# A change to a kernel

A Trainium2 kernel in raw Bass. Each change is traced through the code before it is run; then its result is given, and at the end why.

## The inputs

From the reference program:

~~~python
kernel_name = 'mk_decoder_preln_d1_seqx_r4_866df9'
~~~

The reference program's inputs, by name, type and shape:

~~~text
x: float32 [16, 256, 256]
ctx_1024: float32 [16, 256, 256]
L0_attn_ln1_w: float32 [256]
L0_attn_Wq: float32 [256, 256]
L0_attn_Wk: float32 [256, 256]
L0_attn_Wv: float32 [256, 256]
L0_attn_rel_bias: float32 [32, 16]
L0_attn_scale: float32 [16]
L0_attn_Wo: float32 [256, 256]
L0_attn_ln2_w: float32 [256]
L0_attn_W1: float32 [256, 1024]
L0_attn_W2: float32 [1024, 256]
L0_xattn_Wq: float32 [256, 256]
L0_xattn_Wk: float32 [256, 256]
L0_xattn_Wv: float32 [256, 256]
L0_xattn_Wo: float32 [256, 256]
L0_xattn_lambda_param: float32 []
L0_xattn_ln1_g: float32 [256]
L0_xattn_ln1_b: float32 [256]
L0_xattn_ln2_g: float32 [256]
L0_xattn_ln2_b: float32 [256]
L0_xattn_ffn_w1: float32 [256, 1024]
L0_xattn_ffn_b1: float32 [1024]
L0_xattn_ffn_w2: float32 [1024, 256]
L0_xattn_ffn_b2: float32 [256]
L0_ffn_scale: float32 [256]
L0_ffn_centroids: float32 [8, 256]
L0_ffn_up_w: float32 [8, 256, 1024]
L0_ffn_down_w: float32 [8, 512, 256]
~~~

## The kernel

This version passes the check below. Parts that the changes do not touch are left out, as marked.

~~~python
from contextlib import ExitStack
import numpy as np
import concourse.bass as bass
import concourse.mybir as mybir
F32 = mybir.dt.float32
F32R = mybir.dt.float32r
F16 = mybir.dt.float16
BF16 = mybir.dt.bfloat16
I32 = mybir.dt.int32
U32 = mybir.dt.uint32
ALU = mybir.AluOpType
ACT = mybir.ActivationFunctionType
AX_X = mybir.AxisListType.X
P = 128
B, S, D = 16, 256, 256
T = S // P
C = D // P
H0, D0 = 16, 16
H1, D1 = 8, 32
HID = 1024
J = HID // P
E = 8
EH = 512
EJ = EH // P
BUCKETS = 32
NT = B * T
TILES_MAX = NT + E - 1
SHARED = 23040
QUARTERS = 4
ROUTE_IN_TILE = 25
ROUTE_EXPERTS = ROUTE_IN_TILE + QUARTERS + 3
ROUTE_ALL = ROUTE_EXPERTS + 6
RN_STEPS = 15
SCOLS = S + P + 1
GROUP = 4
TOP_BANKS = (3, 7)
COPIES = P // H0
NPA, NPB = 8, 6
def a_s(*heads):
    return ("score", "A", heads)
def b_s(*heads):
    return ("score", "B", heads)
PLAN = [a_s(0, 1), a_s(2, 3), ("lengths", "C", 0), ("out", "D", 0), ("out", "D", 1), ("rows", "C", 0)]
# ... lines 44 to 49 left out
    def add(banks, jobs):
        out.extend((job, banks[n % len(banks)]) for n, job in enumerate(jobs))
# ... lines 52 to 75 left out
UNSIGNALLED = ("A.o0", "A.o1", "B.o0", "B.o1")
BANKS, BANK_OF = {}, {}
# ... lines 78 to 80 left out
SPLIT = ("w11", "w01", "w02",)
SPLIT_FROM = 3
PHASES = [(0, 1, "P"), (1, 1, "PA"), (2, 1, "PAB"), (3, 1, "PABD"), (4, B - 4, "PABDC"), (B, 1, "ABDC"),
          (B + 1, 1, "BDC"), (B + 2, 1, "DC"), (B + 3, 1, "C")]
class Turn:
    def __init__(self, phase, k):
        self.first, self.count, self.stages = PHASES[phase]
        self.phase, self.k = phase, k
    def batch(self, stage):
        return self.k + (self.first - "PABDC".index(stage))
    def _before(self, job, counted):
        bank = [j for j in BANKS[BANK_OF[job]] if counted(j)]
        before = sum(n * sum(j[0] in st for j in bank) for _, n, st in PHASES[:self.phase])
        mine = [j for j in bank if j[0] in self.stages]
        return self.k * len(mine) + (before + mine.index(job))
    def used(self, job):
        return self._before(job, lambda j: True)
    def signalled(self, job):
        return self._before(job, lambda j: j not in UNSIGNALLED)
def build(nc, d):
    ctx = ExitStack()
    with ctx:
        _build(nc, d, ctx)
def _build(nc, d, ctx):
    def sem(name):
        return ctx.enter_context(nc.semaphore(name))
    def sbuf(stack, name, shape, dt=F32):
        return stack.enter_context(nc.sbuf_tensor(name, shape, dt))
    LONE = (mybir.EngineType.Pool, mybir.EngineType.SP)
    s_passed = {e: sem(f"waits_passed_{n}") for n, e in enumerate(LONE + (mybir.EngineType.DVE,))}
    def wait(eng, s, value, lone=False):
        if isinstance(value, int):
            if value > 0:
                eng.wait_ge(s, value)
            return
        eng.wait_ge(s, value)
        if lone or eng.engine in LONE:
            eng.sem_inc(s_passed[eng.engine], 1)
    toep = nc.dram_tensor("toep", (H0, P, 3 * P), F32, kind="Internal")
    rows_x = nc.dram_tensor("rows_x", (B * S, D), F32, kind="Internal")
    rows_skip = nc.dram_tensor("rows_skip", (B * S, D), F32, kind="Internal")
    hi_of = {name: nc.dram_tensor(f"rounded_{name}", (P, C * HID), F32, kind="Internal") for name in SPLIT}
    low_of = {name: nc.dram_tensor(f"low_{name}", (P, C * HID), F32, kind="Internal") for name in SPLIT}
    bank = [ctx.enter_context(nc.psum_tensor(f"bank{n}", [P, 512], F32)) for n in range(8)]
    bank_full = [sem(f"bank_full{n}") for n in range(8)]
    bank_free = [sem(f"bank_free{n}") for n in range(8)]
    def claim(pe, turn, job):
        wait(pe, bank_free[BANK_OF[job]], turn.used(job))
        return bank[BANK_OF[job]]
    def full(eng, turn, job):
        wait(eng, bank_full[BANK_OF[job]], turn.signalled(job) + 1)
        return bank[BANK_OF[job]]
    def taken(eng, turn, job, lone=False):
        wait(eng, bank_free[BANK_OF[job]], turn.used(job) + 1, lone)
    def f_sem(job):
        return bank_full[BANK_OF[job]]
    def e_sem(job):
        return bank_free[BANK_OF[job]]
    ident = sbuf(ctx, "ident", [P, P])
# ... lines 140 to 164 left out
        at = [0]
        def carve(name, shape, dt=F32):
            n = int(np.prod(shape[1:]))
            place[name] = at[0]
            words = n if dt not in (F16, BF16) else n // 2
            start = at[0]
            at[0] += -(-words // 8) * 8
            assert at[0] <= SHARED, f"{name} finds no room"
            view = shared[0:shape[0], start:start + words]
            if dt != F32:
                view = view.bitcast(dt)
            dims = "abcd"[:len(shape) - 1]
            return view.rearrange(f"p ({' '.join(dims)}) -> p {' '.join(dims)}", **dict(zip(dims, shape[1:])))
# ... lines 178 to 231 left out
    def doubles(stack, sizes, wanted):
        made, at = {}, 0
        for name, words in sizes:
            if name not in wanted:
                sbuf(stack, f"under_{name}", [P, words])
                continue
            alias, shape = wanted[name]
            made[alias] = sbuf(stack, alias, shape, F32R)
            if words > C * HID and name != "made0":
                sbuf(stack, f"above_{name}", [P, words - int(np.prod(shape[1:]))])
        return made
# ... lines 243 to 255 left out
    def in_a(name, shape, dt=F32):
        words = int(np.prod(shape[1:])) // (2 if dt == F16 else 1)
        in_pa.append((name, words))
        return sbuf(pa, name, shape, dt)
# ... lines 260 to 289 left out
    flat_h = a_hT[:].rearrange("p j s -> p (j s)")
    def flat(ap):
        return ap.rearrange("p a b -> p (a b)")
    s_hi, s_low = (sem(n) for n in ("weights_rounded_aside", "weights_low_parts_made"))
# ... lines 294 to 302 left out
    PER_BATCH = {
# ... lines 304 to 312 left out
    sig = {name: sem(name) for name in PER_BATCH}
    def after(eng, name, batch, n=None, lone=False):
        per = PER_BATCH[name]
        wait(eng, sig[name], batch * per + (per if n is None else n), lone)
    s_toep, s_tp, s_bd, s_bmax, s_eb, s_cent, s_lam, s_pe_setup, s_sc = map(sem, (
        "toeplitz_written", "toeplitz_read", "bias_by_distance", "bias_prefix_max", "eb_made",
        "centroid_norms", "lambda_chain", "pe_setup", "qscale_made"))
    def bc(ap, n):
        return ap.unsqueeze(len(ap.shape)).to_broadcast(list(ap.shape) + [n])
    def over_t(ap):
        return ap.unsqueeze(1).to_broadcast([P, T, D])
    def tok(t):
        return slice(t * P, (t + 1) * P)
    block = ctx.enter_context(nc.Block())
    ctx.enter_context(nc.allow_non_contiguous_dma(reason="a few vectors laid over partitions, once"))
    def w_view(ap):
        return ap.rearrange("(c p) n -> p c n", p=P)
    def on_all(ap):
        return ap.rearrange("(o n) -> o n", o=1).to_broadcast([P, ap.shape[0]])
    bias_loads = [(onehot, d["bucket_onehot"]), (relb[:], d["L0_attn_rel_bias"])]
# ... lines 333 to 356 left out
    BIAS_LOADED, ALL_LOADED, QK_LOADED, V_LOADED, A_LOADED, LATER_LOADED = (
        16 * len(loads) for loads in (bias_loads, setup_loads, qk_loads, v_loads, a_loads, later_loads))
    CONSTS = 9
# ... lines 360 to 362 left out
    def of_batch(tiles, b):
        one = tiles[b:b + 1] if isinstance(b, int) else tiles[bass.ds(b, 1)]
        return one.rearrange("o p t n -> (o p) t n")
    def each(eng, body, skip=0):
        for phase, (_, count, _) in list(enumerate(PHASES))[skip:]:
            if count == 1:
                body(Turn(phase, 0))
            else:
                with eng.Fori(0, count) as k:
                    body(Turn(phase, k))
# ... lines 373 to 386 left out
    down = sbuf(ctx, "down", [P, E, EJ, D])
    p3 = carver()
    m_row = p3("m_row", [P, 2, 2, 1], U32)
    m_token = p3("m_token", [P, 2, 1], U32)
    m_in = p3("m_in", [P, 2, D])
    m_skip = p3("m_skip", [P, 2, D])
    m_xT = p3("m_xT", [P, 2, C, P])
    m_sg = p3("m_sg", [P, 2, EH])
    m_h = p3("m_h", [P, 2, EH])
    m_hT = p3("m_hT", [P, 2, EJ, P])
    m_out = p3("m_out", [P, 2, D])
# ... lines 398 to 421 left out
    tri = p3("tri", [P, P])
    ones_nt = p3("ones_nt", [P, NT])
    s_iota, s_numbered = sem("iotas_made"), sem("one_hot_numbered")
    BY_TILE = {"m_loaded": 16, "m_skip": 16, "m_row": 1, "m_x": 1, "m_xT": 1, "m_up": 1, "m_silu": 1,
               "m_h": 1, "m_ht": 1, "m_hT": 1, "m_down": 1, "m_out": 1, "m_stored": 16}
    mig = [{name: sem(f"{name}{u}") for name in BY_TILE} for u in range(2)]
    def after_tile(eng, name, k, u, n=1):
        wait(eng, mig[u][name], (k + n) * BY_TILE[name])
    def phase1_over(eng):
        after(eng, "c_expert", B - 1)
        after(eng, "c_rows", B - 1)
        after(eng, "c_stored", B - 1)
    PAIRS = (TILES_MAX - 1) // 2
    H_BANK, DOWN_BANK = (6, 2), (7, 4)
    def tile_steps(eng, body):
        body(0, 2, 2, 2)
        with eng.Fori(0, PAIRS - 3) as k:
            body(k + 1, 2, 2, 2)
        body(PAIRS - 2, 2, 2, TILES_MAX - 2 * PAIRS)
        body(PAIRS - 1, 2, TILES_MAX - 2 * PAIRS, 0)
        if TILES_MAX > 2 * PAIRS:
            body(PAIRS, 1, 0, 0)
    @block.sync
    def _(sp):
        for dst, src in bias_loads:
            sp.dma_start(dst, src).then_inc(s_bias, 16)
        sp.dma_start(x_in[:], of_batch(x_tiles, 0)).then_inc(sig["a_loaded"], 16)
        for dst, src in setup_loads:
            sp.dma_start(dst, src).then_inc(s_setup_dma, 16)
        for dst, src in qk_loads:
            sp.dma_start(dst, src).then_inc(s_qk, 16)
        sp.wait_ge(s_bd, 2)
        by_row = toep.ap().rearrange("h (g i) m -> (h g) i m", g=COPIES)
        sp.dma_start(by_row, bd.unsqueeze(1).to_broadcast([P, P // COPIES, 3 * P])).then_inc(s_toep, 16)
        sp.wait_ge(s_toep, 16)
        for half, loaded in enumerate((s_tp, s_tp2)):
            for t in range(T):
                shifted = bass.AP(tensor=toep, offset=half * 8 * 3 * P * P + P + (T - 1 - t) * P,
                                  ap=[[3 * P - 1, P], [3 * P * P, 8], [1, P]])
                sp.dma_start(eb[:, 8 * half:8 * half + 8, tok(t)], shifted).then_inc(loaded, 16)
        for dst, src in a_loads:
            sp.dma_start(dst, src).then_inc(s_a_loaded, 16)
        for dst, src in later_loads:
            sp.dma_start(dst, src).then_inc(s_later, 16)
        def load_experts():
            after(sp, "b_xl", B - 1)
            for e in range(E):
                sp.dma_start(up[:, e], w_view(d["L0_ffn_up_w"][e])).then_inc(s_wmoe, 16)
                sp.dma_start(down[:, e], w_view(d["L0_ffn_down_w"][e])).then_inc(s_wmoe, 16)
        def turn(it):
            if it.first == B + 1:
                load_experts()
            if it.first == SPLIT_FROM:
# ... lines 475 to 477 left out
                for name in SPLIT:
                    sp.dma_start(flat(weight_hi[name][:]).bitcast(F32), hi_of[name].ap()).then_inc(s_round[name], 16)
            if "P" in it.stages and it.first > 0:
                b = it.batch("P")
# ... lines 482 to 488 left out
            if it.first == SPLIT_FROM - 1:
                for n, name in enumerate(SPLIT):
                    sp.wait_ge(s_hi, n + 1)
                    sp.dma_start(hi_of[name].ap(), made_low[n % 2].bitcast(F32)).then_inc(s_hi_out[name], 16)
                    sp.wait_ge(s_low, n + 1)
                    sp.dma_start(low_of[name].ap(), made_low[n % 2].bitcast(F32)).then_inc(s_low_out[name], 16)
            if "A" in it.stages and it.first >= SPLIT_FROM:
                full(sp, it, f"A.s{H0 - 1}")
                sp.dma_start(flat(w01_low[:]).bitcast(F32), low_of["w01"].ap()).then_inc(s_low_in["w01"], 16)
                after(sp, "a_p_used", it.batch("A"))
                sp.dma_start(flat(w02_low[:]).bitcast(F32), low_of["w02"].ap()).then_inc(s_low_in["w02"], 16)
            if "B" in it.stages:
                after(sp, "b_p_used", it.batch("B"))
                if it.first == SPLIT_FROM - 1:
                    sp.wait_ge(s_low_out["w11"], 16)
                sp.dma_start(flat(w11_low[:]).bitcast(F32), low_of["w11"].ap()).then_inc(s_low_in["w11"], 16)
            if "C" in it.stages:
                b = it.batch("C")
# ... lines 507 to 511 left out
    def _(act):
        copy = nc.scalar.copy
# ... lines 514 to 517 left out
        def copy_tops(rounds):
            for n in rounds:
                act.wait_ge(s_top_full, n + 1)
                pair = bias_max[n // 4][:, 2 * (n % 4):2 * (n % 4) + 2]
                copy(pair, bank[TOP_BANKS[n % 2]][:].rearrange("p (h s) -> p h s", s=S)).then_inc(s_top, 1)
        copy_tops(range(4))
        def bias_exp():
            for q in range(H0 // GROUP):
                act.wait_ge(s_eb, 2 * q + 2)
                part = eb[:, GROUP * q:GROUP * q + GROUP, 0:S + P]
                nc.scalar.activation(part, part, ACT.Exp).then_inc(s_exp, 1)
        def round_aside(which):
            for n in which:
                if n == 0:
                    act.wait_ge(s_w, 4 * C + 3)
                if n == 2:
                    act.wait_ge(s_low_out[SPLIT[0]], 16)
                copy(made_low[n % 2], flat(weight[SPLIT[n]][:])).then_inc(s_hi, 1)
        def evacuate(it, job, dst, view=None):
            src = full(act, it, job)[:]
            copy(dst, src if view is None else view(src)).then_inc(e_sem(job), 1)
        def turn(it):
            A, Bb, Dd, Cc = (st in it.stages for st in "ABDC")
            a, b, dd, c = (it.batch(st) for st in "ABDC")
            def scaled_rows():
                after(act, "c_norms", c)
                for t in range(T):
                    after(act, "c_xs", c, t + 1)
                    nc.scalar.activation(c_rows[:, t, 0:D], c_rows[:, t, 0:D], ACT.Copy, scale=c_sc[:, 6, t:t + 1]
                                         ).then_inc(sig["c_rows"], 1)
# ... lines 548 to 551 left out
            if Dd:
                copy(flat(d_qT_hi[:]), full(act, it, "D.q")[:]).then_inc(sig["d_qhi"], 1)
            if A:
                for t in range(T):
# ... lines 556 to 560 left out
            def high(job, dst):
                ps = full(act, it, job)
                copy(dst[:].rearrange("p c s -> p (c s)"), ps[:]).then_inc(sig["b_hi"], 1)
            if Bb:
                high("B.k", b_kh)
                evacuate(it, "B.x", b_xT[:].rearrange("p c s -> p (c s)"))
            def hidden(n):
                ps = full(act, it, f"D.h{n}")
                nc.scalar.activation(b_hT[:, 2 * n], ps[:, 0:S], ACT.Relu, bias=b11[:, 2 * n:2 * n + 1])
                nc.scalar.activation(b_hT[:, 2 * n + 1], ps[:, S:], ACT.Relu,
                                     bias=b11[:, 2 * n + 1:2 * n + 2]).then_inc(e_sem(f"D.h{n}"), 1)
# ... lines 572 to 594 left out
            if A:
                if not isinstance(a, int) or a > 0:
                    after(act, "b_mv", a - 1)
                copy(x_keep[:], x_in[:]).then_inc(sig["a_kept"], 1)
                if it.first == 1:
                    bias_exp()
# ... lines 601 to 637 left out
            if Bb:
                if Dd:
                    after(act, "x1_kept2", dd)
                copy(x1_keep[:], x1[:]).then_inc(sig["x1_kept"], 1)
            if Cc:
                for t in range(T):
# ... lines 644 to 647 left out
            if A and it.first >= SPLIT_FROM:
                copy(flat(a_zT_hi[:]), full(act, it, "A.z")[:]).then_inc(sig["a_zhi"], 1)
            elif A:
                evacuate(it, "A.z", a_xnT[:].rearrange("p c s -> p (c s)"))
# ... lines 652 to 666 left out
                if A:
                    taken(act, it, "A.z")
                    after(act, "a_xy", a)
                for t in range(T):
                    nc.scalar.activation(a_xl[:, t], x_in[:, t], ACT.Identity, scale=a_sc[:, 1, t:t + 1],
                                         bias=a_sc[:, 7, t:t + 1]).then_inc(sig["a_xl"], 1)
        each(act, turn)
        act.wait_ge(s_iota, 8)
        act.wait_ge(s_route, ROUTE_IN_TILE)
        nc.scalar.activation(number[:, :, 1], in_tile[:], ACT.Copy, scale=io_p[:, 0:1]).then_inc(s_numbered, 1)
        def transposed(k, u):
            after_tile(act, "m_x", k, u)
            copy(m_xT[:, u].rearrange("p c s -> p (c s)"), bank[u][:, 0:C * P]).then_inc(mig[u]["m_xT"], 1)
        def step(k, n, nxt, nxt2):
            for u in range(n):
                after_tile(act, "m_up", k, u)
                nc.scalar.activation(m_sg[:, u], bank[3 + 2 * u][:], ACT.Silu).then_inc(mig[u]["m_silu"], 1)
                after_tile(act, "m_ht", k, u)
                copy(m_hT[:, u].rearrange("p j s -> p (j s)"), bank[H_BANK[u]][:]).then_inc(mig[u]["m_hT"], 1)
            for u in range(nxt):
                transposed(k + 1, u)
        transposed(0, 0)
        transposed(0, 1)
        tile_steps(act, step)
    @block.gpsimd
    def _(pool):
        done = [0]
        def const(ins):
            ins.then_inc(s_const, 1)
            done[0] += 1
        const(pool.memset(ident[:], 0.0))
        const(pool.memset(ident16[:], 0.0))
        const(pool.memset(ones[:], 1.0))
# ... lines 700 to 721 left out
        def power(out, in_, name):
            pool.tensor_tensor(out, in_, mhalf[:, 0:out.shape[-1]], ALU.pow).then_inc(sig[name], 1)
# ... lines 724 to 748 left out
        def layer(mv, rs, name, batch, eps):
            pool.tensor_scalar(rs[:, 0], mv[:, :, 1], eps, None, ALU.add).then_inc(sig[name], 1)
            after(pool, name, batch, 1)
            power(rs[:, 1], rs[:, 0], name)
# ... lines 753 to 803 left out
        for io, pattern, base, by_partition in (
                (io_e, [[1, E]], 0, 0), (io_t, [[P, NT]], 0, 0), (io_i, [[1, TILES_MAX]], 0, 0), (io_n, [[1, NT]], 0, 0),
                (io_r, [[1, P]], 0, 0), (io_p, [[1, 1]], 1, 1)):
            pool.iota(io[:], pattern=pattern, base=base, channel_multiplier=by_partition,
                      allow_small_or_imprecise_dtypes=True).then_inc(s_iota, 1)
        pool.memset(ones_nt[:], 1.0).then_inc(s_iota, 1)
        pool.affine_select(out=tri[:], in_=ones[:], compare_op=ALU.is_gt, fill=0.0, base=0, pattern=[[1, P]],
# ... lines 811 to 813 left out
        pool.tensor_tensor(number[:, :, 0], in_tile[:], io_n[:].unsqueeze(2).to_broadcast([P, NT, TILES_MAX]),
                           ALU.mult).then_inc(s_numbered, 1)
        def gather(dst, src, rows, name, u):
            pool.indirect_dma_start(out=dst[:, u], out_offset=None, in_=src.ap(),
                                    in_offset=bass.IndirectOffsetOnAxis(ap=rows, axis=0)
                                    ).then_inc(mig[u][name], 16)
        pool.wait_ge(s_route, ROUTE_ALL)
        for u in range(2):
            gather(m_in, rows_x, sorted_row[:, u:u + 1], "m_loaded", u)
        for u in range(2):
            gather(m_skip, rows_skip, sorted_row[:, u:u + 1], "m_skip", u)
        for u in range(2):
            after_tile(pool, "m_x", 0, u)
            gather(m_in, rows_x, sorted_row[:, 2 + u:3 + u], "m_loaded", u)
        def step(k, n, nxt, nxt2):
            for u in range(nxt2):
                after_tile(pool, "m_x", k + 1, u)
                after_tile(pool, "m_row", k, u)
                gather(m_in, rows_x, m_row[:, 0, u], "m_loaded", u)
            for u in range(n):
                after_tile(pool, "m_out", k, u)
                pool.indirect_dma_start(
                    out=d["out"], out_offset=bass.IndirectOffsetOnAxis(ap=m_token[:, u], axis=0),
                    in_=m_out[:, u], in_offset=None, bounds_check=B * S - 1, oob_is_err=False,
                ).then_inc(mig[u]["m_stored"], 16)
                if u < nxt:
                    gather(m_skip, rows_skip, m_row[:, 1, u], "m_skip", u)
        tile_steps(pool, step)
        for u in range(2):
            pool.wait_ge(mig[u]["m_stored"], 16 * ((TILES_MAX + 1 - u) // 2))
    @block.vector
    def _(dve):
        tt, ts = dve.tensor_tensor, dve.tensor_scalar
        def scale_rows(w, n, loaded, value):
            dve.wait_ge(loaded, value)
            for c in range(C):
                ts(w[:, c], w[:, c], ln0[:, n, c:c + 1], None, ALU.mult).then_inc(s_w, 1)
        def scale_b_weights():
            dve.wait_ge(s_later, LATER_LOADED)
            ts(w1q[:], w1q[:], float(D1) ** -0.5, None, ALU.mult).then_inc(s_w, 1)
            dve.wait_ge(s_lam, 4)
            ts(w1o[:], w1o[:], lam[:, 0:1], None, ALU.mult).then_inc(s_w, 1)
        def fold_gain():
            dve.wait_ge(s_fold, 1)
            tt(b11[:], bank[0][:, 0:J], b11[:], ALU.add).then_inc(s_w, 1)
            for c in range(C):
                ts(w11[:, c], w11[:, c], gain1[:, 0, c:c + 1], None, ALU.mult).then_inc(s_w, 1)
        def subtract_maxima():
            for q in range(H0 // GROUP):
                if q % 2 == 0:
                    dve.wait_ge((s_tp, s_tp2)[q // 2], 16 * T)
                dve.wait_ge(s_top, 2 * q + 2)
                heads = slice(GROUP * q, GROUP * q + GROUP)
                top = bias_max[q // 2][:, GROUP * (q % 2):GROUP * (q % 2) + GROUP]
                tt(eb[:, heads, S:S + P], eb[:, heads, P:S], top[:, :, 0:P], ALU.subtract).then_inc(s_eb, 1)
                dve.wait_ge(s_eb, 2 * q + 1)
                tt(eb[:, heads, 0:S], eb[:, heads, 0:S], top, ALU.subtract).then_inc(s_eb, 1)
        def low_parts(which):
            for n in which:
                dve.wait_ge(s_hi, n + 1)
                dve.wait_ge(s_hi_out[SPLIT[n]], 16)
                tt(made_low[n % 2], flat(weight[SPLIT[n]][:]), made_low[n % 2].bitcast(F32), ALU.subtract).then_inc(s_low, 1)
        def rest(it, job, dst, hi, name, n=None):
            ps = full(dve, it, job)
            first = SPLIT_FROM - 1 if name[0] == "a" else 0
            wait(dve, sig[name], (it.batch("D" if name == "d_qhi" else "A") - first) * PER_BATCH[name] + (n or 1))
            if n:
                ins = dve.scalar_tensor_tensor(flat(dst), ps[:], 0.0, flat(hi).bitcast(F32), ALU.max, ALU.subtract)
            else:
                ins = tt(flat(dst), ps[:], flat(hi).bitcast(F32), ALU.subtract)
            ins.then_inc(e_sem(job), 1)
        def rest_of_hidden(it, which):
            for n in which:
                part = slice(2 * n, 2 * n + 2)
                rest(it, f"A.h{n}", a_hT_low[:, part], a_hT_hi[:, part], "a_hhi", n + 1)
        def stats(x, st, mv, s_stats, s_mv, batch):
            for t in range(T):
                dve.bn_stats(st[:, t], x[:, t]).then_inc(sig[s_stats], 1)
            for t in range(T):
                after(dve, s_stats, batch, t + 1, lone=True)
                dve.bn_aggr(mv[:, t], st[:, t]).then_inc(sig[s_mv], 1)
        def shifted(out, x, mv, scale, name):
            for t in range(T):
                ts(out[:, t], x[:, t], mv[:, t, 0:1], scale[:, t:t + 1], ALU.subtract,
                   ALU.mult).then_inc(sig[name], 1)
# ... lines 899 to 924 left out
        def turn(it):
            A, Bb, Dd, Cc = (st in it.stages for st in "ABDC")
            a, b, dd, c = (it.batch(st) for st in "ABDC")
            def nearest():
                after(dve, "c_nx", c)
                for t in range(T):
                    ts(c_tmp[:, t], cnorm[:], c_nx[:, t:t + 1], None, ALU.add).then_inc(sig["c_tmp"], 1)
                after(dve, "c_tmp", c)
                ps = full(dve, it, "C.dist")
# ... lines 934 to 944 left out
            def low(job, n, lo, hi):
                after(dve, "b_hi", b, n)
                tt(lo[:].rearrange("p c s -> p (c s)"), bank[BANK_OF[job]][:],
                   hi[:].bitcast(F32).rearrange("p c s -> p (c s)"), ALU.subtract).then_inc(e_sem(job), 1)
            def inverse_lengths(a, between):
                x, xh, y, u, w = (a_nw[:, n] for n in range(5))
                step = [0]
                def link(ins, ready=True):
                    ins.then_inc(sig["a_rn"], 1)
                    step[0] += 1
                    if ready:
                        after(dve, "a_rn", a, step[0])
# ... lines 957 to 979 left out
            def low_k():
                if Bb:
                    low("B.k", 1, b_kl, b_kh)
# ... lines 983 to 986 left out
            def heads(t):
                ps = bank[BANK_OF[f"A.qk{t}"]]
                tt(a_hat[:, t].rearrange("p (h d) -> p h d", d=D0), ps[:].rearrange("p (h d) -> p h d", d=D0),
                   bc(a_rn[:, t], D0), ALU.mult).then_inc(e_sem(f"A.qk{t}"), 1)
# ... lines 991 to 997 left out
            def maxima(jobs):
                for n in jobs if Bb else ():
                    ps = full(dve, it, f"B.m{n}")
                    dve.tensor_reduce(b_nm[:, n // 4, :, n % 4, 0:1], ps[:].rearrange("p (m s) -> p m s", s=S), AX_X,
                                      ALU.max, negate=True).then_inc(e_sem(f"B.m{n}"), 1)
# ... lines 1003 to 1126 left out
        dve.wait_ge(s_lam, 1)
        ts(lam[:, 1:2], lam[:, 1:2], 1.0, None, ALU.add).then_inc(s_lam, 1)
        dve.wait_ge(s_lam, 2)
        dve.reciprocal(lam[:, 2:3], lam[:, 1:2]).then_inc(s_lam, 1)
        dve.wait_ge(s_lam, 3)
        ts(lam[:, 0:1], lam[:, 2:3], -1.0, 1.0, ALU.mult, ALU.add).then_inc(s_lam, 1)
        dve.wait_ge(s_pe_setup, 2)
        ts(cent_t[:].rearrange("p c e -> p (c e)"), bank[1][:, 0:C * E], 2.0, None, ALU.mult).then_inc(s_cent, 1)
        dve.wait_ge(s_cent, 1)
        tt(cent_sq[:], cent_t[:], cent_t[:], ALU.mult).then_inc(s_cent, 1)
        dve.wait_ge(s_pe_setup, 3)
        ts(cnorm[:], bank[2][:, 0:E], 0.25, None, ALU.mult).then_inc(s_cent, 1)
        dve.wait_ge(s_cent, 3)
        dve.wait_ge(s_sc, 2)
        dve.wait_ge(s_qk, QK_LOADED)
        for c in range(C):
            ts(w0qk[:, c], w0qk[:, c], ln0[:, 0, c:c + 1], None, ALU.mult).then_inc(s_w, 1)
        scale_rows(w0v, 0, s_v, V_LOADED)
        dve.wait_ge(s_const, CONSTS)
# ... lines 1146 to 1150 left out
        def chain(ins):
            ins.then_inc(s_route, 1)
            link[0] += 1
            dve.wait_ge(s_route, link[0])
        def over(ap, n, m):
            return ap.unsqueeze(1).to_broadcast([P, n, m])
        chain(tt(oh[:], bc(expert_of[:], E), over(io_e[:], NT, E), ALU.is_equal))
# ... lines 1158 to 1187 left out
        assert link[0] == ROUTE_EXPERTS
        dve.wait_ge(s_pp, 2)
        found = bank[2][:, 0:2 * TILES_MAX].rearrange("p (w i) -> p w i", w=2)
        chain(ts(r_id[:, 0], found[:, 1], 0.0, float(B * S + 1), ALU.is_equal, ALU.mult))
        chain(ts(r_id[:, 1], found[:, 0], float(P), -1.0, ALU.mult, ALU.add))
        chain(tt(r_id[:, 2], r_id[:, 0], found[:, 1], ALU.add))
        chain(tt(r_id[:, 2], r_id[:, 2], r_id[:, 1], ALU.add))
        chain(ts(r_id[:, 3], r_id[:, 2], float(B * S - 1), None, ALU.min))
        chain(dve.tensor_copy(sorted_row[:], r_id[:, 3]))
        assert link[0] == ROUTE_ALL
        def of_tile(which, i):
            return r_id[:, which, i:i + 1] if isinstance(i, int) else r_id[:, which, bass.ds(i, 1)]
        def step(k, n, nxt, nxt2):
            for u in range(n):
                after_tile(dve, "m_silu", k, u)
                tt(m_h[:, u], bank[2 + 2 * u][:], m_sg[:, u], ALU.mult).then_inc(mig[u]["m_h"], 1)
            for u in range(nxt2):
                after_tile(dve, "m_loaded", k + 1, u)
                ts(m_row[:, 0, u], of_tile(3, 2 * k + 4 + u), 1.0, None, ALU.mult).then_inc(mig[u]["m_row"], 1)
            for u in range(n):
                after_tile(dve, "m_stored", k, u, 0)
                ts(m_token[:, u], of_tile(2, 2 * k + u), 1.0, None, ALU.mult)
                after_tile(dve, "m_down", k, u)
                after_tile(dve, "m_skip", k, u)
                if u < nxt:
                    ts(m_row[:, 1, u], of_tile(3, 2 * k + 2 + u), 1.0, None, ALU.mult)
                tt(m_out[:, u], bank[DOWN_BANK[u]][:, 0:D], m_skip[:, u], ALU.add).then_inc(mig[u]["m_out"], 1)
        tile_steps(dve, step)
    @block.tensor
    def _(pe):
        mm = nc.tensor.matmul
        def product(out, lhsT, rhs, first=True, last=True, **kw):
            return mm(out, lhsT=lhsT, rhs=rhs, start=first, stop=last, **kw)
        pe.wait_ge(s_relb, 1)
        product(bank[0][:, 0:S], relb_rows.rearrange("b h g -> b (h g)"), onehot).then_inc(s_pe_setup, 1)
        pe.wait_ge(s_setup_dma, ALL_LOADED)
        pe.wait_ge(s_const, CONSTS)
        for c in range(C):
            ins = nc.tensor.transpose(bank[1][:, c * E:(c + 1) * E], cent[:, c * P:(c + 1) * P], ident[0:E, 0:E])
# ... lines 1227 to 1231 left out
        def spread_tops(rounds):
            for n in rounds:
                if n >= 2:
                    pe.wait_ge(s_top, n - 1)
                for h in (2 * n, 2 * n + 1):
                    row = ident[:, COPIES * h:COPIES * h + 1].to_broadcast([P, P])
                    ins = product(bank[TOP_BANKS[n % 2]][:, h % 2 * S:h % 2 * S + S], row, top_rows)
                ins.then_inc(s_top_full, 1)
# ... lines 1240 to 1243 left out
        def transposes(it, job, x):
            ps = claim(pe, it, job)
            for c in range(C):
                for t in range(T):
                    ins = nc.tensor.transpose(ps[:, c * S + t * P:c * S + (t + 1) * P], x[:, t, c * P:(c + 1) * P],
                                              ident[:])
            ins.then_inc(f_sem(job), 1)
        def rows_out(it, job, xT, w, of_tile=tok):
            ps = claim(pe, it, job)
            for t in range(T):
                for c in range(C):
                    ins = product(ps[:, t * D:(t + 1) * D], xT[:, c, of_tile(t)], w[:, c, :], c == 0, c == C - 1)
            ins.then_inc(f_sem(job), 1)
        def cols_out(it, job, xT, w, first_chunk):
            ps = claim(pe, it, job)
            for m in range(2):
                for c in range(C):
                    at = (first_chunk + m) * P
                    ins = product(ps[:, m * S:(m + 1) * S], w[:, c, at:at + P], xT[:, c, :], c == 0, c == C - 1)
            ins.then_inc(f_sem(job), 1)
# ... lines 1264 to 1277 left out
        def scores_a(it, heads):
            rows = {n: slice(64 * (n % 2), 64 * (n % 2) + 64) for n in heads}
            ps = {n: claim(pe, it, f"A.s{n}") for n in heads}
            for n in heads:
                product(ps[n][:, 0:S], a_kT[rows[n], n // 2, 0:P], a_qT[rows[n], n // 2, :])
            for n in heads:
                product(ps[n][:, S:SCOLS], a_kT[rows[n], n // 2, P:], a_qT[rows[n], n // 2, 0:SCOLS - S]
                        ).then_inc(f_sem(f"A.s{n}"), 1)
# ... lines 1286 to 1368 left out
            def rough(jobs):
                ps = {n: claim(pe, it, f"B.m{n}") for n in jobs}
                for m in range(C):
                    for n in jobs:
                        r = 32 * (n % 4)
                        ins = product(ps[n][:, m * S:(m + 1) * S], b_qh[r:r + 32, m, tok(n // 4)],
                                      b_kh[r:r + 32, m, :])
                        if m == C - 1:
                            ins.then_inc(f_sem(f"B.m{n}"), 1)
# ... lines 1378 to 1415 left out
            def out_eighth(n):
                if n == 0:
                    claim(pe, it, "D.out")
                t, ps = n // 4, bank[BANK_OF["D.out"]]
                for j in range(2 * (n % 4), 2 * (n % 4) + 2):
                    if t == 0 and j % 2 == 0:
                        taken(pe, it, f"D.h{j // 2}")
                    ins = product(ps[:, t * D:(t + 1) * D], b_hT[:, j, tok(t)], w12[:, j, :], j == 0, j == J - 1)
                if n == 7:
                    ins.then_inc(f_sem("D.out"), 1)
# ... lines 1426 to 1510 left out
        product(bank[0][:, 0:NT * E], tri[:], flat)
        product(bank[1][:, 0:NT * E], ones[:], flat).then_inc(s_pp, 1)
        pe.wait_ge(s_numbered, 2)
        for n in range(NT):
            if n % (NT // QUARTERS) == 0:
                pe.wait_ge(s_route, ROUTE_IN_TILE + 1 + n // (NT // QUARTERS))
            ins = product(bank[2][:, 0:2 * TILES_MAX], in_row[:, n], number[:, n].rearrange("p w i -> p (w i)"),
                          n == 0, n == NT - 1)
        ins.then_inc(s_pp, 1)
        pe.wait_ge(s_route, ROUTE_ALL)
        pe.wait_ge(s_wmoe, 16 * 2 * E)
        def transpose_in(k, u):
            after_tile(pe, "m_loaded", k, u)
            after_tile(pe, "m_xT", k, u, 0)
            for c in range(C):
                ins = nc.tensor.transpose(bank[u][:, c * P:(c + 1) * P], m_in[:, u, c * P:(c + 1) * P], ident[:])
            ins.then_inc(mig[u]["m_x"], 1)
        transpose_in(0, 0)
        transpose_in(0, 1)
        def step(k, n, nxt, nxt2):
            expert = []
            for u in range(n):
                i = 2 * k + u
                at = tile_expert[0:1, i:i + 1] if isinstance(i, int) else tile_expert[0:1, bass.ds(i, 1)]
                expert.append(pe.value_load(at, min_val=0, max_val=E - 1))
            def up_half(u, half):
                for c in range(C):
                    w = up[:, bass.ds(expert[u], 1), c, half * EH:(half + 1) * EH]
                    ins = product(bank[2 + 2 * u + half][:], m_xT[:, u, c], w.rearrange("p o n -> p (o n)"),
                                  c == 0, c == C - 1)
                return ins
            def turn_hidden(u):
                after_tile(pe, "m_h", k, u)
                if u == 0:
                    after_tile(pe, "m_hT", k, 0, 0)
                for j in range(EJ):
                    ins = nc.tensor.transpose(bank[H_BANK[u]][:, j * P:(j + 1) * P], m_h[:, u, j * P:(j + 1) * P],
                                              ident[:])
                ins.then_inc(mig[u]["m_ht"], 1)
            def down_tile(u):
                after_tile(pe, "m_hT", k, u)
                if u == 0:
                    after_tile(pe, "m_out", k, 0, 0)
                for j in range(EJ):
                    w = down[:, bass.ds(expert[u], 1), j, :]
                    ins = product(bank[DOWN_BANK[u]][:, 0:D], m_hT[:, u, j], w.rearrange("p o n -> p (o n)"), j == 0,
                                  j == EJ - 1)
                ins.then_inc(mig[u]["m_down"], 1)
            after_tile(pe, "m_xT", k, 0)
            after_tile(pe, "m_h", k, 0, 0)
            after_tile(pe, "m_hT", k, 1, 0)
            up_half(0, 0)
            up_half(0, 1).then_inc(mig[0]["m_up"], 1)
            if n == 2:
                after_tile(pe, "m_xT", k, 1)
                after_tile(pe, "m_h", k, 1, 0)
                after_tile(pe, "m_out", k, 1, 0)
                up_half(1, 1)
            turn_hidden(0)
            if n == 2:
                up_half(1, 0).then_inc(mig[1]["m_up"], 1)
            down_tile(0)
            if n == 2:
                turn_hidden(1)
            for u in range(nxt):
                transpose_in(k + 1, u)
            if n == 2:
                down_tile(1)
        tile_steps(pe, step)
_INS = ["x", "ctx_1024", "L0_attn_ln1_w", "L0_attn_Wq", "L0_attn_Wk", "L0_attn_Wv", "L0_attn_rel_bias",
        "L0_attn_scale", "L0_attn_Wo", "L0_attn_ln2_w", "L0_attn_W1", "L0_attn_W2", "L0_xattn_Wq", "L0_xattn_Wk",
        "L0_xattn_Wv", "L0_xattn_Wo", "L0_xattn_lambda_param", "L0_xattn_ln1_g", "L0_xattn_ln1_b",
        "L0_xattn_ln2_g", "L0_xattn_ln2_b", "L0_xattn_ffn_w1", "L0_xattn_ffn_b1", "L0_xattn_ffn_w2",
        "L0_xattn_ffn_b2", "L0_ffn_scale", "L0_ffn_centroids", "L0_ffn_up_w", "L0_ffn_down_w"]
def bucket_onehot():
    dist = np.arange(S)
    exact = BUCKETS // 2
    safe = np.maximum(dist, 1).astype(np.float32)
    ratio = np.log(safe / np.float32(exact)) / np.float32(np.log(128 / exact)) * np.float32(BUCKETS - exact)
    bucket = np.where(dist < exact, dist, np.minimum(exact + ratio.astype(np.int32), BUCKETS - 1))
    return (np.arange(BUCKETS)[:, None] == bucket[None, :]).astype(np.float32)
def kernel(**inputs):
# ... lines 1593 to 1596 left out
    for name in _INS:
# ... lines 1598 to 1601 left out
        d[name] = nc.dram_tensor(f"in_{name}", a.shape, mybir.dt.from_np(a.dtype), kind="ExternalInput").ap()
    a = bucket_onehot()
    arrays["in_bucket_onehot"] = a
    d["bucket_onehot"] = nc.dram_tensor("in_bucket_onehot", a.shape, F32, kind="ExternalInput").ap()
    d["out"] = nc.dram_tensor("out_rows", (B * S, D), F32, kind="ExternalOutput").ap()
# ... lines 1607 to 1610 left out
~~~

## The check

Each version is built for the chip and then run in the instruction-level simulator with its race detector on. The run must end, and the outputs must be finite and agree with the reference within bounds. A version can fail by a data race, a semaphore race, a deadlock, NaN or inf, wrong values, a read of memory that it has not written, or a refusal by the build. The simulator fills memory that was never written with NaN and refuses most reads of bytes that still belong to an earlier tile.

## Change 1, to the kernel above

~~~diff
--- before.py
+++ after.py
@@ -431,16 +431,21 @@
         after(eng, "c_expert", B - 1)
         after(eng, "c_rows", B - 1)
         after(eng, "c_stored", B - 1)
-    PAIRS = (TILES_MAX - 1) // 2
-    H_BANK, DOWN_BANK = (6, 2), (7, 4)
+    PAIRS = TILES_MAX // 2
+    H_BANK = (6, 1)
+    assert TILES_MAX == 2 * PAIRS + 1
+    def x_bank(u):
+        return bank[0][:, u * C * P:(u + 1) * C * P]
+    def down_bank(u):
+        return bank[7][:, u * D:(u + 1) * D]
     def tile_steps(eng, body):
         body(0, 2, 2, 2)
-        with eng.Fori(0, PAIRS - 3) as k:
-            body(k + 1, 2, 2, 2)
-        body(PAIRS - 2, 2, 2, TILES_MAX - 2 * PAIRS)
-        body(PAIRS - 1, 2, TILES_MAX - 2 * PAIRS, 0)
-        if TILES_MAX > 2 * PAIRS:
-            body(PAIRS, 1, 0, 0)
+        body(1, 2, 2, 2)
+        with eng.Fori(0, PAIRS - 4) as k:
+            body(k + 2, 2, 2, 2)
+        body(PAIRS - 2, 2, 2, 1)
+        body(PAIRS - 1, 2, 1, 0)
+        body(PAIRS, 1, 0, 0)
     @block.sync
     def _(sp):
         for dst, src in bias_loads:
@@ -676,15 +681,16 @@
         nc.scalar.activation(number[:, :, 1], in_tile[:], ACT.Copy, scale=io_p[:, 0:1]).then_inc(s_numbered, 1)
         def transposed(k, u):
             after_tile(act, "m_x", k, u)
-            copy(m_xT[:, u].rearrange("p c s -> p (c s)"), bank[u][:, 0:C * P]).then_inc(mig[u]["m_xT"], 1)
+            copy(m_xT[:, u].rearrange("p c s -> p (c s)"), x_bank(u)).then_inc(mig[u]["m_xT"], 1)
         def step(k, n, nxt, nxt2):
-            for u in range(n):
-                after_tile(act, "m_up", k, u)
-                nc.scalar.activation(m_sg[:, u], bank[3 + 2 * u][:], ACT.Silu).then_inc(mig[u]["m_silu"], 1)
-                after_tile(act, "m_ht", k, u)
-                copy(m_hT[:, u].rearrange("p j s -> p (j s)"), bank[H_BANK[u]][:]).then_inc(mig[u]["m_hT"], 1)
-            for u in range(nxt):
-                transposed(k + 1, u)
+            for u in range(2):
+                if u < n:
+                    after_tile(act, "m_up", k, u)
+                    nc.scalar.activation(m_sg[:, u], bank[3 + 2 * u][:], ACT.Silu).then_inc(mig[u]["m_silu"], 1)
+                    after_tile(act, "m_ht", k, u)
+                    copy(m_hT[:, u].rearrange("p j s -> p (j s)"), bank[H_BANK[u]][:]).then_inc(mig[u]["m_hT"], 1)
+                if u < nxt:
+                    transposed(k + 1, u)
         transposed(0, 0)
         transposed(0, 1)
         tile_steps(act, step)
@@ -825,19 +831,26 @@
         for u in range(2):
             after_tile(pool, "m_x", 0, u)
             gather(m_in, rows_x, sorted_row[:, 2 + u:3 + u], "m_loaded", u)
+        def store(k, u, n, more):
+            after_tile(pool, "m_out", k, u, n)
+            pool.indirect_dma_start(
+                out=d["out"], out_offset=bass.IndirectOffsetOnAxis(ap=m_token[:, u], axis=0),
+                in_=m_out[:, u], in_offset=None, bounds_check=B * S - 1, oob_is_err=False,
+            ).then_inc(mig[u]["m_stored"], 16)
+            if more:
+                gather(m_skip, rows_skip, m_row[:, 1, u], "m_skip", u)
+        def next_rows(k, u):
+            after_tile(pool, "m_x", k + 1, u)
+            after_tile(pool, "m_row", k, u)
+            gather(m_in, rows_x, m_row[:, 0, u], "m_loaded", u)
         def step(k, n, nxt, nxt2):
-            for u in range(nxt2):
-                after_tile(pool, "m_x", k + 1, u)
-                after_tile(pool, "m_row", k, u)
-                gather(m_in, rows_x, m_row[:, 0, u], "m_loaded", u)
-            for u in range(n):
-                after_tile(pool, "m_out", k, u)
-                pool.indirect_dma_start(
-                    out=d["out"], out_offset=bass.IndirectOffsetOnAxis(ap=m_token[:, u], axis=0),
-                    in_=m_out[:, u], in_offset=None, bounds_check=B * S - 1, oob_is_err=False,
-                ).then_inc(mig[u]["m_stored"], 16)
-                if u < nxt:
-                    gather(m_skip, rows_skip, m_row[:, 1, u], "m_skip", u)
+            if not isinstance(k, int) or k > 0:
+                store(k, 1, 0, n == 2)
+            if nxt2 > 0:
+                next_rows(k, 0)
+            store(k, 0, 1, nxt > 0)
+            if nxt2 > 1:
+                next_rows(k, 1)
         tile_steps(pool, step)
         for u in range(2):
             pool.wait_ge(mig[u]["m_stored"], 16 * ((TILES_MAX + 1 - u) // 2))
@@ -1197,21 +1210,31 @@
         assert link[0] == ROUTE_ALL
         def of_tile(which, i):
             return r_id[:, which, i:i + 1] if isinstance(i, int) else r_id[:, which, bass.ds(i, 1)]
+        def next_row(k, u):
+            after_tile(dve, "m_loaded", k + 1, u)
+            ts(m_row[:, 0, u], of_tile(3, 2 * k + 4 + u), 1.0, None, ALU.mult).then_inc(mig[u]["m_row"], 1)
+        def hidden_tile(k, u):
+            after_tile(dve, "m_silu", k, u)
+            tt(m_h[:, u], bank[2 + 2 * u][:], m_sg[:, u], ALU.mult).then_inc(mig[u]["m_h"], 1)
+        def sum_out(k, u, back, more):
+            after_tile(dve, "m_stored", k, u, -back)
+            ts(m_token[:, u], of_tile(2, 2 * k + u - 2 * back), 1.0, None, ALU.mult)
+            after_tile(dve, "m_down", k, u, 1 - back)
+            after_tile(dve, "m_skip", k, u, 1 - back)
+            if more:
+                ts(m_row[:, 1, u], of_tile(3, 2 * k + 2 + u - 2 * back), 1.0, None, ALU.mult)
+            tt(m_out[:, u], down_bank(u), m_skip[:, u], ALU.add).then_inc(mig[u]["m_out"], 1)
         def step(k, n, nxt, nxt2):
-            for u in range(n):
-                after_tile(dve, "m_silu", k, u)
-                tt(m_h[:, u], bank[2 + 2 * u][:], m_sg[:, u], ALU.mult).then_inc(mig[u]["m_h"], 1)
-            for u in range(nxt2):
-                after_tile(dve, "m_loaded", k + 1, u)
-                ts(m_row[:, 0, u], of_tile(3, 2 * k + 4 + u), 1.0, None, ALU.mult).then_inc(mig[u]["m_row"], 1)
-            for u in range(n):
-                after_tile(dve, "m_stored", k, u, 0)
-                ts(m_token[:, u], of_tile(2, 2 * k + u), 1.0, None, ALU.mult)
-                after_tile(dve, "m_down", k, u)
-                after_tile(dve, "m_skip", k, u)
-                if u < nxt:
-                    ts(m_row[:, 1, u], of_tile(3, 2 * k + 2 + u), 1.0, None, ALU.mult)
-                tt(m_out[:, u], bank[DOWN_BANK[u]][:, 0:D], m_skip[:, u], ALU.add).then_inc(mig[u]["m_out"], 1)
+            hidden_tile(k, 0)
+            if nxt2 > 0:
+                next_row(k, 0)
+            if not isinstance(k, int) or k > 0:
+                sum_out(k, 1, 1, n == 2)
+            if n == 2:
+                hidden_tile(k, 1)
+            if nxt2 > 1:
+                next_row(k, 1)
+            sum_out(k, 0, 0, nxt > 0)
         tile_steps(dve, step)
     @block.tensor
     def _(pe):
@@ -1523,59 +1546,59 @@
             after_tile(pe, "m_loaded", k, u)
             after_tile(pe, "m_xT", k, u, 0)
             for c in range(C):
-                ins = nc.tensor.transpose(bank[u][:, c * P:(c + 1) * P], m_in[:, u, c * P:(c + 1) * P], ident[:])
+                ins = nc.tensor.transpose(x_bank(u)[:, c * P:(c + 1) * P], m_in[:, u, c * P:(c + 1) * P], ident[:])
             ins.then_inc(mig[u]["m_x"], 1)
         transpose_in(0, 0)
         transpose_in(0, 1)
         def step(k, n, nxt, nxt2):
-            expert = []
-            for u in range(n):
-                i = 2 * k + u
+            expert = {}
+            def choose(u, i):
                 at = tile_expert[0:1, i:i + 1] if isinstance(i, int) else tile_expert[0:1, bass.ds(i, 1)]
-                expert.append(pe.value_load(at, min_val=0, max_val=E - 1))
-            def up_half(u, half):
+                expert[u] = pe.value_load(at, min_val=0, max_val=E - 1)
+            def up_half(u, half, x_low_new):
                 for c in range(C):
                     w = up[:, bass.ds(expert[u], 1), c, half * EH:(half + 1) * EH]
                     ins = product(bank[2 + 2 * u + half][:], m_xT[:, u, c], w.rearrange("p o n -> p (o n)"),
                                   c == 0, c == C - 1)
                 return ins
+            def up_tile(u):
+                after_tile(pe, "m_xT", k, u)
+                after_tile(pe, "m_h", k, u, 0)
+                up_half(u, 1, True)
+                up_half(u, 0, False).then_inc(mig[u]["m_up"], 1)
             def turn_hidden(u):
                 after_tile(pe, "m_h", k, u)
-                if u == 0:
-                    after_tile(pe, "m_hT", k, 0, 0)
+                after_tile(pe, "m_hT", k, u, 0)
                 for j in range(EJ):
                     ins = nc.tensor.transpose(bank[H_BANK[u]][:, j * P:(j + 1) * P], m_h[:, u, j * P:(j + 1) * P],
                                               ident[:])
                 ins.then_inc(mig[u]["m_ht"], 1)
-            def down_tile(u):
-                after_tile(pe, "m_hT", k, u)
-                if u == 0:
-                    after_tile(pe, "m_out", k, 0, 0)
+            def down_tile(u, back):
+                after_tile(pe, "m_hT", k, u, 1 - back)
+                after_tile(pe, "m_out", k, u, -back)
                 for j in range(EJ):
-                    w = down[:, bass.ds(expert[u], 1), j, :]
-                    ins = product(bank[DOWN_BANK[u]][:, 0:D], m_hT[:, u, j], w.rearrange("p o n -> p (o n)"), j == 0,
-                                  j == EJ - 1)
+                    w = down[:, bass.ds(expert[u - 2 * back], 1), j, :]
+                    ins = product(down_bank(u), m_hT[:, u, j], w.rearrange("p o n -> p (o n)"), j == 0, j == EJ - 1)
                 ins.then_inc(mig[u]["m_down"], 1)
-            after_tile(pe, "m_xT", k, 0)
-            after_tile(pe, "m_h", k, 0, 0)
-            after_tile(pe, "m_hT", k, 1, 0)
-            up_half(0, 0)
-            up_half(0, 1).then_inc(mig[0]["m_up"], 1)
+            further = not isinstance(k, int) or k > 0
+            choose(0, 2 * k)
+            if further:
+                choose(-1, 2 * k - 1)
+            up_tile(0)
+            if further:
+                down_tile(1, 1)
             if n == 2:
-                after_tile(pe, "m_xT", k, 1)
-                after_tile(pe, "m_h", k, 1, 0)
-                after_tile(pe, "m_out", k, 1, 0)
-                up_half(1, 1)
+                choose(1, 2 * k + 1)
             turn_hidden(0)
+            if nxt > 0:
+                transpose_in(k + 1, 0)
             if n == 2:
-                up_half(1, 0).then_inc(mig[1]["m_up"], 1)
-            down_tile(0)
+                up_tile(1)
+            down_tile(0, 0)
             if n == 2:
                 turn_hidden(1)
-            for u in range(nxt):
-                transpose_in(k + 1, u)
-            if n == 2:
-                down_tile(1)
+            if nxt > 1:
+                transpose_in(k + 1, 1)
         tile_steps(pe, step)
 _INS = ["x", "ctx_1024", "L0_attn_ln1_w", "L0_attn_Wq", "L0_attn_Wk", "L0_attn_Wv", "L0_attn_rel_bias",
         "L0_attn_scale", "L0_attn_Wo", "L0_attn_ln2_w", "L0_attn_W1", "L0_attn_W2", "L0_xattn_Wq", "L0_xattn_Wk",
~~~

### Trace

1. The diff, hunk by hunk.
- `tile_steps`: `PAIRS = TILES_MAX // 2`, an assert, two peeled bodies, a `Fori` over `PAIRS - 4`. Banks: `H_BANK = (6, 1)`; `x_bank(u)` puts both u in bank 0, 256 columns each; `down_bank(u)` puts both u in bank 7, 256 columns each.
- ACT: per u, silu, `m_hT` copy, then `transposed(k + 1, u)`.
- Pool: `store` and `next_rows`; the store of tile (k-1, 1) moves into step k.
- DVE: `next_row`, `hidden_tile`, `sum_out`; the sum of (k-1, 1) moves into step k.
- PE: the down product of (k-1, 1) moves into step k; transposes are spread; `expert` becomes a dict.

2. Trips. NT = 32 and E = 8 give TILES_MAX = 39, PAIRS = 19, and 39 == 2*19+1 holds. Bodies are k = 0, 1, then 2..16 (15 trips), 17 with (2,2,1), 18 with (2,1,0), 19 with (1,0,0). That makes 39 tiles. `next_row(16, u)` names tiles 36 and 37, and `next_row(17, 0)` names 38. `sum_out` at k = 18 with back 1 fetches the row for 2*18+2+1-2 = 37, which is (18,1). Indices close.

3. Wait values with `-back`. `after_tile(dve, "m_stored", k, u, -back)` gives (k-1)*16: 0 at k = 1 (no wait), 16 at k = 2. The store of (k-2,1) is number k-1 on u = 1, so the value fits. `down_tile(1, 1)` waits `m_hT[1]` >= k and `m_out[1]` >= k-1, the counts for tile (k-1,1). `expert[u - 2 * back]` is `expert[-1]`, set by `choose(-1, 2 * k - 1)`, tile (k-1,1). The final pool waits are 16*20 and 16*19, matching 20 and 19 stores.

4. Does a cycle exist? In step k, DVE runs hidden(k,0), next_row(k,0), sum_out(k-1,1), hidden(k,1), next_row(k,1), sum_out(k,0). `next_row(k,0)` needs `m_loaded[0]` >= 16(k+2), issued by Pool in step k-1 (or the prologue). sum_out(k-1,1) needs down_tile(1,1), which PE issues after up_tile(0). hidden(k,1) needs silu(k,1), which follows transposed(k+1,0) on ACT, which needs transpose_in(k+1,0), which PE issues before up_tile(1). Pool's store(k-1,1) needs only that sum. At k = 19, `n == 2` is false and PE, ACT and DVE each skip u = 1 alike. No cycle appears.

5. SBUF reuse. `m_xT[0]` is overwritten by transposed(k+1,0) after ACT waited `m_up`(k,0). `m_hT[0]` is overwritten after `m_ht`(k+1,0), behind down_tile(0,0) of k on PE. `m_hT[1]` is overwritten after turn_hidden(1) of k, behind down_tile(1,1). `m_sg[u]` is overwritten after `m_ht`, which follows `m_h`. `m_in[u]` is refilled after `m_x`; `m_skip[u]` after `m_out`; `m_row[:, 1, u]` after the earlier gather's `m_skip` count; `m_token` after `m_stored`. These are ordered.

6. Banks 2 to 6 and 1. `up_tile(u)` waits `m_h[u]` >= k, so DVE has read bank 2+2u and, through `m_silu`, ACT has read 3+2u. `turn_hidden(u)` waits `m_hT[u]` >= k before writing bank 6 or 1. Each has one tile in flight.

7. Bank 0, steady state. Can PE write one half while ACT copies the other? transpose_in(k+1,0) comes behind turn_hidden(0), whose `m_h[0]` >= k+1 implies silu(k,0), which follows transposed(k,1) in ACT's FIFO. transpose_in(k+1,1) comes behind turn_hidden(1), whose `m_h[1]` >= k+1 implies silu(k,1), which follows transposed(k+1,0). In the loop both halves are ordered.

8. Bank 0, prologue. PE issues `transpose_in(0, 0)` then `transpose_in(0, 1)`. The first increments `m_x[0]`, and ACT's `transposed(0, 0)` waits `m_x[0]` >= 1 and reads bank 0 columns 0 to 255. The second waits `m_loaded[1]` >= 16 and `after_tile(pe, "m_xT", k, u, 0)`, which is value 0 and emits no wait. It writes bank 0 columns 256 to 511, all partitions. Nothing makes PE wait for `m_xT[0]` between the two. Before the change these were banks 0 and 1. Both gathers were issued before PE's `s_wmoe` wait, so the second transposes can start directly behind the first, just as ACT reads. The Trainium skill's PSUM page says two engines on one bank and quadrant at once collide even on disjoint columns.

9. Bank 7, PE writing the lower half against DVE reading the upper. In step k PE reaches `down_tile(0, 0)` with `m_hT[0]` >= k+1 and `m_out[0]` >= k. DVE's sum_out(k-1,1) reads columns 256 to 511 and signals `m_out[1]` = k. PE's latest waits on DVE by then are `m_h[0]` >= k+1 (before that sum in DVE order), `m_h[1]` >= k and `m_out[0]` >= k, both from step k-1. None covers the sum, which may itself be held by `m_skip` or `m_stored` DMAs. Same bank, no order.

10. Bank 7 the other way. `down_tile(1, 1)` in step k waits `m_hT[1]` >= k and `m_out[1]` >= k-1. sum_out(k-1,0), the last DVE work of step k-1, signals `m_out[0]` = k and reads columns 0 to 255. PE's preceding `up_tile(0)` needs `m_h[0]` >= k, which is hidden(k-1,0), earlier on DVE. The wait that would prove the sum finished, `m_h[0]` >= k+1, stands in turn_hidden(0), after the down product. So this pair is also unordered.

11. Could separate halves be harmless? Values alone would be: the down groups run whole on PE, and a start in one half clears bits but leaves the other half's data. The collision rule, though, goes by bank and quadrant, not by address. The old layout gave x banks 0 and 1, and down banks 7 and 4.

12. Weighing. Indices, counts, SBUF reuse and progress close. What fails is bank exclusion: certain to be unordered at the prologue's bank 0, met first, and again in bank 7 on every trip. The left-out parts do not bear on these lines. The forecast is a PSUM bank conflict reported as a data race; the remaining doubt is whether the detector compares banks or only addresses.

Verdict before the run: it fails with a data race (chance of passing: 20 in 100).

### Result

The version failed with a data race.

~~~text
PsumBankConflict: PSUM bank conflict (core 0): PE WRITE(bank0) and the earlier Activation READ(bank0) both use PSUM bank 0, partitions 0-31, and nothing orders them: the earlier instruction is Activation instruction #1115 and engine PE is only synchronized with Activation instructions through #1114.
Prior Instruction I-1180 : ACT TensorCopy wait:S[m_x0]>=1 out=[dt.float32@shared_set+1040:[[23040, 128], [1, 256]]] in=[dt.float32@bank0_set:[[512, 128], [1, 256]]]  update:S[m_xT0]++1
Current Instruction I-6451 :  PE Matmult wait:S[m_loaded1]>=16 out=[dt.float32@bank0_set+256:[[512, 128], [1, 128]]] in=[dt.float32@ident_set:[[128, 128], [1, 128]], dt.float32@shared_set+272:[[23040, 128], [1, 128]]] start_tensor_calc=True stop_tensor_calc=True is_transpose=True tile_size=(128, 128) tile_position=(0, 0) 
~~~

## Trying a fix

Step 8 found this: instruction I-6451, the PE transpose into `bank0_set+256`, waits only `m_loaded1`, while I-1180, Activation #1115, reads bank 0 and signals `m_xT0`. Steps 9 and 10 name the same slip in bank 7. PE must also wait for the other half's evacuation: `m_xT` or `m_out` of `1 - u`.

~~~diff
--- before.py
+++ after.py
@@ -1546,4 +1546,5 @@
             after_tile(pe, "m_loaded", k, u)
             after_tile(pe, "m_xT", k, u, 0)
+            after_tile(pe, "m_xT", k, 1 - u, u)
             for c in range(C):
                 ins = nc.tensor.transpose(x_bank(u)[:, c * P:(c + 1) * P], m_in[:, u, c * P:(c + 1) * P], ident[:])
@@ -1577,4 +1578,5 @@
                 after_tile(pe, "m_hT", k, u, 1 - back)
                 after_tile(pe, "m_out", k, u, -back)
+                after_tile(pe, "m_out", k, 1 - u, 0)
                 for j in range(EJ):
                     w = down[:, bass.ds(expert[u - 2 * back], 1), j, :]
~~~

`transpose_in(k, 1)` now waits `m_xT[0]` >= k+1 and `transpose_in(k, 0)` waits `m_xT[1]` >= k. Both down products wait k on the other `m_out`, which covers `sum_out` of (k-1, 1) or (k-1, 0). Each awaited evacuation needs only PE work issued earlier, so no cycle arises, and the tail counts of 19 are reached. The remaining risk is an ordering fault elsewhere in the reshaped loop that the first stop hid; the recount found none, so passing is likely. Chance of passing: 88 in 100.

The patched version passed the check.

The run confirms that the conflict is gone and that no deadlock follows; the version was not run on a chip. The patch cures the fault and gives up the overlap of a PE write with the other half's evacuation. The bank 7 hunk was not tested alone. "needs only PE work issued earlier" is false for the sums: `sum_out` also waits for the `m_skip` and `m_stored` DMAs. No cycle follows, since Pool issues those DMAs without waiting for any PE work that stands after the new wait. The kept same-half waits add no order beyond the new ones.

## Why change 1 failed

The rule comes from the Trainium skill's PSUM page: two engines must not access one bank and quadrant at once, and disjoint columns do not help. Before the change, `bank[u]` put the x tiles of the two `u` in banks 0 and 1, and `DOWN_BANK` put their down products in banks 7 and 4. On a chip, overlapping accesses would be harmed: the page measures a TensorE write against a ScalarE read as `PSUM_COLLISION`, with mostly wrong data for the reader.

The trace in hindsight. Step 8 decided it. It has one unsupported sentence: "Both gathers were issued before PE's `s_wmoe` wait". Pool's gathers and PE's wait both come after `ROUTE_ALL`, and no printed line orders them with each other; the conflict does not need it.

The result settles step 12's doubt: the checker goes by bank, since the columns are disjoint. The bank 7 faults of steps 9 and 10 were never reported by a run, because the first conflict stopped the version. The code supports them, and the patched version has neither: its `m_out` wait of k on the other half covers both sums. The left-out lines carried no weight.

To carry over. When tiles that lay in different PSUM banks are moved into one bank, check that any two accesses by different engines to the same quadrant of that bank are ordered, by a wait or by a chain of waits and engine order, whichever columns they touch. Check the prologue too, where a wait on a count of 0 is no wait.
